# A change to a kernel

A Trainium2 kernel in raw Bass. Each change is traced through the code before it is run; then its result is given, and at the end why.

## The inputs

From the reference program:

~~~python
kernel_name = 'mk_xattn_seq_d1_seqx_r4_17b4b7'
_drawn_inputs = setup_inputs
def setup_inputs(seed: int=0):
    np.random.seed(seed)
    _w = jnp.asarray
    def _rec_inputs():
        import jax
        import jax.numpy as jnp
        _rk = jax.random.key(seed)
        x = -0.000719 + 1.001 * jax.random.normal(jax.random.fold_in(_rk, 1), (8, 512, 320), jnp.float32)
        _lenS = 512 - jax.random.randint(jax.random.fold_in(_rk, 7), (8,), 0, max(1, 512 // 4) + 1, jnp.int32)
        _lenS2 = 512 - jax.random.randint(jax.random.fold_in(_rk, 8), (8,), 0, max(1, 512 // 4) + 1, jnp.int32)
        _ctx_2048P = jax.random.normal(jax.random.fold_in(_rk, 11), (8, 16, 512), jnp.float32)
        _ctx_2048c = jax.random.dirichlet(jax.random.fold_in(_rk, 511), 0.3 * jnp.ones((16,), jnp.float32), (8, 512))
        _ctx_2048t = jnp.einsum('bsk,bkd->bsd', _ctx_2048c, _ctx_2048P)
        _ctx_2048t = _ctx_2048t * jax.lax.rsqrt(jnp.mean(jnp.square(_ctx_2048t)) + 1e-12) * 0.953939
        ctx_2048 = 0.00257118 + 0.99863 * (_ctx_2048t + 0.3 * jax.random.normal(jax.random.fold_in(_rk, 611), (8, 512, 512), jnp.float32))
        fside_S_0 = jax.random.uniform(jax.random.fold_in(_rk, 12), (512,), jnp.float32, 0.0, 0.999706)
        return (x, ctx_2048, fside_S_0)
    x, ctx_2048, fside_S_0 = _rec_inputs()
    def _L0_xattn_setup():
        import jax, jax.numpy as jnp
        import numpy as np
        HEADS = 20
        NUM_TOKENS = 4
        IP_SCALE = 1.0
        SEM_SCALE = 0.5
        RESCALE = 1.0
        EPS = 1e-12
        def _l2norm(x, axis=-1):
            n = jnp.sqrt(jnp.sum(x * x, axis=axis, keepdims=True))
            return x / jnp.maximum(n, EPS)
        key = jax.random.key(seed)
        ks = jax.random.split(key, 10)
        B, S, C = (2, 256, 320)
        T, E = (81, 512)
        inp = {'hidden_states': jax.random.normal(ks[0], (B, S, C), jnp.float32), 'encoder_hidden_states': jax.random.normal(ks[1], (B, T, E), jnp.float32), 'spatial_mask': jax.random.uniform(ks[2], (S,), jnp.float32), 'W_q': jax.random.normal(ks[3], (C, C), jnp.float32) * C ** (-0.5), 'W_k': jax.random.normal(ks[4], (E, C), jnp.float32) * E ** (-0.5), 'W_v': jax.random.normal(ks[5], (E, C), jnp.float32) * E ** (-0.5), 'W_k_ip': jax.random.normal(ks[6], (E, C), jnp.float32) * E ** (-0.5), 'W_v_ip': jax.random.normal(ks[7], (E, C), jnp.float32) * E ** (-0.5), 'W_out': jax.random.normal(ks[8], (C, C), jnp.float32) * C ** (-0.5), 'b_out': jnp.zeros((C,), jnp.float32)}
        return inp
    _L0_xattn_all = _L0_xattn_setup()
    _L0_xattn_in = {k: v for k, v in _L0_xattn_all.items() if k in ('W_q', 'W_k', 'W_v', 'W_k_ip', 'W_v_ip', 'W_out', 'b_out')}
    del _L0_xattn_all
    return {'x': x, 'ctx_2048': ctx_2048, 'fside_S_0': fside_S_0, 'L0_xattn_W_q': _L0_xattn_in['W_q'], 'L0_xattn_W_k': _L0_xattn_in['W_k'], 'L0_xattn_W_v': _L0_xattn_in['W_v'], 'L0_xattn_W_k_ip': _L0_xattn_in['W_k_ip'], 'L0_xattn_W_v_ip': _L0_xattn_in['W_v_ip'], 'L0_xattn_W_out': _L0_xattn_in['W_out'], 'L0_xattn_b_out': _L0_xattn_in['b_out']}
def setup_inputs(seed=0):
    import zlib
    import numpy as np
    out = dict(_drawn_inputs(seed))
    spreads = {'L0_xattn_b_out': (0.0, 0.1)}
    factors = {}
    for name, (base, spread) in spreads.items():
        noise = np.random.default_rng([zlib.crc32(name.encode()), seed]).standard_normal(out[name].shape)
        drawn = base * np.exp(spread * noise) if base else spread * noise
        out[name] = jnp.asarray(drawn.astype(out[name].dtype))
    for name, factor in factors.items():
        out[name] = (out[name] * factor).astype(out[name].dtype)
    return out
~~~

## The kernel

This version passes the check below. Parts that the changes do not touch are left out, as marked.

~~~python
import concourse.bass as bass
from concourse import mybir
from contextlib import ExitStack
def xattn_kernel(
    nc: bass.Bass,
    x: bass.AP,
    ctx: bass.AP,
    spatial_mask: bass.AP,
    w_q: bass.AP,
    w_k: bass.AP,
    w_v: bass.AP,
    w_k_ip: bass.AP,
# ... lines 13 to 16 left out
):
    fp32 = mybir.dt.float32
    fp16 = mybir.dt.float16
# ... lines 20 to 22 left out
    AX = mybir.AxisListType
    B, S, C = x.shape
    E = ctx.shape[2]
    N_IP = 4
    T = ctx.shape[1] - N_IP
# ... lines 28 to 33 left out
    P = 128
    ST = S // P
    TT = 4
    TP = T // TT
    ET = E // P
# ... lines 39 to 42 left out
    PROB_SCALE = 2.0 ** 14
    GRAM_TOP = 2.0 ** 14
    VW_PART = D + N_IP
    VCOLS = 2 * VW_PART + 1
    RCOLS = VW_PART + 1
    U_COLS = [T - TP * k for k in range(TT)]
    GH = [T * k for k in range(TT)]
    UL = [T * TT + sum(U_COLS[:k]) for k in range(TT)]
    U_ALL = T * TT + sum(U_COLS)
    PAIRS = [(0, 0), (1, 0), (2, 0), (0, 1), (1, 1), (0, 2)]
    KS = len(PAIRS) * D
    HEADS = B * H
    UNITS = HEADS * ST
# ... lines 56 to 64 stand in the diff
    u_parts = nc.dram_tensor("u_parts", [B, P, U_ALL], fp16).ap()
    stack = ExitStack()
    with stack:
        def sb(name, shape, dt):
            return stack.enter_context(nc.sbuf_tensor(name, shape, dt))
        def sem(name):
            return stack.enter_context(nc.semaphore(name))
        ident = sb("ident", [P, P], fp32)
        ident16 = sb("ident16", [P, P], fp16)
# ... lines 74 to 77 left out
        wq = sb("wq", [P, 2, NC, C], fp16)
        wkv = sb("wkv", [P, 2 * ET * (2 * C + N_IP)], fp16)
        wk = wkv[:, 0:2 * ET * C].rearrange("p (a e c) -> p a e c", a=2, e=ET)
        wvx = wkv[:, 2 * ET * C:].rearrange("p (a e c) -> p a e c", a=2, e=ET)
# ... lines 82 to 86 left out
        scale = sb("scale", [P, 4], fp32)
        kept_scale = sb("kept_scale", [P, B, 2], fp32)
        reduced = sb("reduced", [P, HEADS, ST, RCOLS], fp32)
        norms = sb("norms", [P, UNITS], fp32)
        x_sb = sb("x_sb", [P, 2, ST, C], fp32)
        u_sb = sb("u_sb", [P, 2, U_ALL], fp16)
        v_ring = sb("v_ring", [P, 2, GROUP, TT, VCOLS], fp16)
        probs = sb("probs", [P, PROB_RING, T], fp32)
        neg_max = sb("neg_max", [P, 4], fp32)
        exp_bias = sb("exp_bias", [P, 4], fp32)
        discard = sb("discard", [P, 2, E], fp32)
        out_raw = sb("out_raw", [P, 4, 2, VCOLS], fp32)
        v_sb = sb("v_sb", [P, H, TT, VCOLS], fp16)
# ... lines 100 to 107 stand in the diff
        q_full = work[:, 0:NC * S].rearrange("p (c s) -> p c s", c=NC)
        resid = work[:, NC * S:2 * NC * S].rearrange("p (r s) -> p r s", r=3)
        sem_parts = sb("sem_parts", [TP, 2, TT, N_IP], fp16)
        gram_hi2 = sb("gram_hi2", [TP, 2, T - TP], fp16)
# ... lines 112 to 128 left out
        ctx_t = carve(P, ET * T).bitcast(fp16).rearrange("p (a e t) -> p a e t", a=2, e=ET)
        x_t = carve(P, NC * S).bitcast(fp16).rearrange("p (a c s) -> p a c s", a=2, c=NC)
        wv_raw = carve(P, ET * C).rearrange("p (e c) -> p e c", e=ET)
        ipn_t = carve(P, ET * ALLIP).bitcast(fp16).rearrange("p (a e i) -> p a e i", a=2, e=ET)
# ... lines 133 to 137 left out
        over_probs = probs[:, :, :].rearrange("p s t -> p (s t)")
        wk_raw = over_probs[:, 0:ET * C].rearrange("p (e c) -> p e c", e=ET)
        wq_raw = over_probs[:, ET * C:(ET + NC) * C].rearrange("p (m c) -> p m c", m=NC)
        w_squares = [late[:, n * ET * C:(n + 1) * ET * C].rearrange("p (e c) -> p e c", c=C) for n in range(3)]
        ip_squares = late[0:ALLIP, 3 * ET * C:3 * ET * C + E]
        NS, U = 2 * ST * C, H * ST
        text = late[:, 0:NS].rearrange("p (a s c) -> p a s c", a=2, s=ST)
        square, root = (late[:, NS + n * UNITS:NS + (n + 1) * UNITS] for n in range(2))
        inv_sum = late[:, NS + 2 * UNITS:NS + 2 * UNITS + 2 * U].rearrange("p (a u) -> p a u", a=2)
# ... lines 147 to 151 left out
        ip_probs_t = sb("ip_probs_t", [96, 2, S], fp32)
        over_u = u_sb[:, :, :].rearrange("p a c -> p (a c)").bitcast(fp32)
        y_sb = over_u[:, 0:ST * C].rearrange("p (s c) -> p s c", s=ST)
        ip_probs = over_u[:, ST * C:ST * C + 2 * ST * HIP].rearrange("p (a s c) -> p a s c", a=2, s=ST)
        bank = [stack.enter_context(nc.psum_tensor(f"bank{j}", [P, 512], fp32)) for j in range(8)]
# ... lines 157 to 164 stand in the diff
        ip_weights_loaded = sem("ip_weights_loaded")
        wq_loaded = sem("wq_loaded")
        wq_padded = sem("wq_padded")
        wk_loaded = sem("wk_loaded")
# ... lines 169 to 208 left out
        values_loaded = [sem(f"values_loaded{n}") for n in range(2)]
        u_loaded = sem("u_loaded")
        flat_padded = sem("flat_padded")
        scores_filled = sem("scores_filled")
# ... lines 213 to 223 stand in the diff
        out_drained = sem("out_drained")
        head_reduced = sem("head_reduced")
        square_ready = sem("square_ready")
        root_ready = sem("root_ready")
# ... lines 228 to 260 left out
        CTX_COL, X_COL, Q_COL, K_COL = range(4)
        V_DOWN, SEM_DOWN = 2.0 ** -16, 2.0 ** -13
        IN_TOP = 2.0 ** 14
        GRAM_SCALE = GRAM_TOP / IN_TOP ** 2
# ... lines 265 to 270 left out
        def apart(eng):
            eng.sem_inc(unwatched, 1)
        def need(eng, signal, count):
            if not isinstance(count, int) or count > 0:
# ... lines 275 to 294 stand in the diff
            for a0, copies in ((0, 3), (3, 2), (5, 1)):
                eng.dma_start(q_ring[a0 * D:(a0 + copies) * D, n], q_parts[b, 0:copies, :, heads, :].rearrange("a d h s -> (a d) h s"))\
                   .then_inc(group_loaded[n], 16)
            for part, (a0, copies) in enumerate(((0, 3), (3, 2), (5, 1))):
                eng.dma_start(k_ring[a0 * D:(a0 + copies) * D, n],
                              k_parts[b, part, :, heads, :].unsqueeze(0).broadcast_to([copies, D, GROUP, T]))\
                   .then_inc(group_loaded[n], 16)
        def load_values(eng, b, i, n):
            eng.dma_start(v_ring[:, n].rearrange("p h k c -> p h (k c)"),
                          v_parts[b, bass.ds(i * GROUP, GROUP), :, :].rearrange("h p c -> p h c")).then_inc(values_loaded[n], 16)
        @block.sync
        def _(sp):
            x_in = x.rearrange("b (s p) c -> b p s c", p=P)
            def load_ctx(b):
                for k in range(TT):
                    sp.dma_start(ctx_sb[:, k, :], ctx[b, k * TP:k * TP + P, :]).then_inc(ctx_loaded, 16)
            sp.dma_start(x_sb[:, 0], x_in[0]).then_inc(x_loaded, 16)
            load_ctx(0)
            for b in range(B):
                sp.dma_start(ip_rows[b * N_IP:(b + 1) * N_IP, 0, :], ctx[b, T:T + N_IP, :]).then_inc(ip_loaded, 16)
            sp.dma_start(wk_ip, w_k_ip.rearrange("(e p) c -> p e c", p=P)).then_inc(ip_weights_loaded, 16)
            sp.dma_start(wv_ip, w_v_ip.rearrange("(e p) c -> p e c", p=P)).then_inc(ip_weights_loaded, 16)
            def store_batch(b):
                for t in range(2 * NC):
                    c0, cn = CT[t % NC]
                    sp.wait_ge(parts_split, R1 + 2 * NC * b + t + 1)
                    dst = (q_parts if t < NC else k_parts)[b].rearrange("a d h s -> (d h) a s")[c0:c0 + cn]
                    n = S if t < NC else T
                    sp.dma_start(dst, parts[0:cn, t, :, 0:n]).then_inc(parts_saved, 16)
                sp.wait_ge(sem_step, 2 * (b + 1))
                sp.dma_start(v_parts[b].rearrange("h p c -> p h c"), v_sb[:, :, :, :].rearrange("p h k c -> p h (k c)"))\
                  .then_inc(v_saved, 16)
                sp.wait_ge(bank_drained[GT_JOB[0]], use(GT_JOB, b))
                sp.wait_ge(bank_drained[G_JOB[-1][0]], use(G_JOB[-1], b))
                sp.dma_start(u_parts[b], u_sb[:, 1, :]).then_inc(u_saved, 16)
            def next_batch(b):
                sp.wait_ge(bank_filled[XT_JOB[-1][0]], use(XT_JOB[-1], b))
                sp.dma_start(x_sb[:, 0], x_in[b + 1]).then_inc(x_loaded, 16)
                sp.wait_ge(bank_filled[CT_JOB[-1][0]], use(CT_JOB[-1], b))
                load_ctx(b + 1)
                store_batch(b)
            sp.wait_ge(row_max_ready, 1)
            next_batch(0)
            with sp.Fori(1, B - 1) as b:
                next_batch(b)
            store_batch(B - 1)
            sp.wait_ge(parts_saved, 1 + 16 * 2 * NC * B)
            sp.wait_ge(v_saved, 1 + 16 * B)
            sp.wait_ge(u_saved, 1 + 16 * B)
            sp.wait_ge(bank_filled[IPS_JOB[0]], use(IPS_JOB, B - 1))
            for n in range(2):
                load_group(sp, 0, n, n)
                load_values(sp, 0, n, n)
            for par in range(2):
# ... lines 349 to 366 stand in the diff
                sp.dma_start(x_sb[:, par], x_in[b]).then_inc(x_reloaded[par], 16)
            out_v = out.rearrange("b (s p) c -> b p s c", p=P)
            def store_y(b):
                for s in range(ST):
                    sp.wait_ge(y_ready, ST * b + s + 1)
                    sp.dma_start(out_v[b, :, s, :], y_sb[:, s, :]).then_inc(y_stored, 16)
            load_x(0, 0)
            load_x(1, 1)
            with sp.Fori(0, B // 2 - 1) as pair:
# ... lines 376 to 380 left out
            sp.wait_ge(y_stored, 16 * ST * B)
        @block.gpsimd
        def _(pool):
            nc.gpsimd.memset(ident[:, :], 0.0).then_inc(consts_made, 1)
# ... lines 385 to 391 left out
            nc.gpsimd.memset(u_sb[:, 1, :], 0.0).then_inc(consts_made, 1)
            nc.gpsimd.memset(spreadmask[:, :, :], 0.0).then_inc(consts_made, 1)
            pool.wait_ge(consts_made, 10)
            nc.gpsimd.affine_select(out=ident[:, :], in_=ident[:, :], compare_op=ALU.not_equal, fill=1.0, base=0,
# ... lines 396 to 419 left out
            def batch(b, first):
                for t in range(2 * NC):
                    cn = CT[t % NC][1]
                    n = S if t < NC else T
                    pool.wait_ge(mid_split, 2 * NC * b + t + 1)
                    nc.gpsimd.tensor_tensor(parts[0:cn, t, 2, 0:n], resid[0:cn, t % R1, 0:n], parts[0:cn, t, 1, 0:n],
                                            ALU.subtract).then_inc(parts_split, 1)
                if first:
# ... lines 428 to 430 left out
                apart(pool)
# ... lines 432 to 435 left out
                apart(pool)
# ... lines 437 to 440 left out
            with pool.Fori(1, B) as b:
                batch(b, False)
            pool.wait_ge(kip_ready, B)
            block_diagonal(vip_bd, vip).then_inc(vip_bd_ready, 1)
# ... lines 445 to 458 stand in the diff
                raw = out_raw[:, 2 * slot:2 * slot + 2].rearrange("p a u c -> p (a u) c")
                nc.gpsimd.tensor_copy(reduced[:, g, :, VW_PART:RCOLS], raw[:, :, VCOLS - 1:VCOLS])
                nc.gpsimd.tensor_tensor(reduced[:, g, :, 0:VW_PART], raw[:, :, 0:VW_PART],
                                        raw[:, :, VW_PART:2 * VW_PART], ALU.add).then_inc(head_reduced, 1)
# ... lines 463 to 479 stand in the diff
            def step(b, par, free):
                if free:
                    pool.wait_ge(text_t_filled, (NC + 1) * (b - 1))
                    apart(pool)
                    apart(pool)
                pool.wait_ge(inv_sum_ready, b + 1)
                apart(pool)
                red_b = reduced[:, bass.ds(b * H, H), :, 0:D]
                inv_b = inv_sum[:, par, :].rearrange("p (h s) -> p h s", s=ST)
                nc.gpsimd.tensor_tensor(text[:, par].rearrange("p s (h d) -> p h s d", d=D), red_b,
                                        inv_b.unsqueeze(3).broadcast_to([P, H, ST, D]), ALU.mult)\
# ... lines 491 to 497 left out
        def _(act):
# ... lines 499 to 507 left out
            def scale_root(b):
                act.wait_ge(top_ready, b + 1)
                nc.scalar.activation(top[:, 1, :], top[:, 0, :], ACT.Sqrt, scale=IN_TOP ** -2).then_inc(top_root_ready, 1)
            act.wait_ge(w_top_ready, 1)
            nc.scalar.activation(w_top[:, 1, :], w_top[:, 0, :], ACT.Sqrt, scale=IN_TOP ** -2).then_inc(w_root_ready, 1)
# ... lines 513 to 517 left out
            def weight_first(w, raw, n):
                nc.scalar.activation(w[:, 0, :, 0:C], raw, ACT.Identity, scale=w_scale[:, n:n + 1]).then_inc(w_hi_split, 1)
            weight_first(wq, wq_raw, 2)
            def ip_tokens():
# ... lines 522 to 525 left out
                nc.scalar.activation(ipn_t[:, 0], bank[1][:, 0:ET * ALLIP].rearrange("p (e i) -> p e i", e=ET),
                                     ACT.Copy, scale=IN_TOP).then_inc(ipn_hi_split, 1)
                act.wait_ge(bank_drained[1], ip_use(1))
            def batch(b, first, last):
                act.wait_ge(bank_drained[SCALE_JOB[0]], use(SCALE_0, 0) if first else use(SCALE_JOB, b - 1))
                apart(act)
                for t in range(IN_TILES):
                    j = (XT_JOB + CT_JOB)[t]
                    act.wait_ge(bank_filled[j[0]], use(j, b))
                    if t < NC:
                        cn = CT[t][1]
                        nc.scalar.activation(x_t[0:cn, 0, t, :], bank[j[0]][0:cn, 0:S], ACT.Identity,
                                             scale=scale[0:cn, X_COL:X_COL + 1]).then_inc(in_hi_split, 1)
                    else:
                        nc.scalar.activation(ctx_t[:, 0, t - NC, :], bank[j[0]][:, 0:T], ACT.Identity,
                                             scale=scale[:, CTX_COL:CTX_COL + 1]).then_inc(in_hi_split, 1)
# ... lines 542 to 550 left out
                def middle(t):
# ... lines 552 to 554 left out
                    nc.scalar.activation(parts[0:cn, t, 1, 0:n], resid[0:cn, t % R1, 0:n], ACT.Copy).then_inc(mid_split, 1)
                act.wait_ge(parts_saved, 1 + 16 * 2 * NC * b)
                for t in range(2 * NC):
                    j, c0, cn = (Q_JOB + K_JOB)[t], *CT[t % NC]
                    act.wait_ge(bank_filled[j[0]], use(j, b))
                    if t < NC:
                        nc.scalar.activation(q_full[0:cn, t, :], bank[j[0]][0:cn, 0:S], ACT.Identity,
                                             scale=scale[0:cn, Q_COL:Q_COL + 1]).then_inc(q_full_ready, 1)
                        nc.scalar.activation(parts[0:cn, t, 0, 0:S], bank[j[0]][0:cn, 0:S], ACT.Identity,
                                             scale=scale[0:cn, Q_COL:Q_COL + 1]).then_inc(hi_split, 1)
                    else:
                        nc.scalar.activation(parts[0:cn, t, 0, 0:T], bank[j[0]][0:cn, 0:T], ACT.Identity,
                                             scale=scale[0:cn, K_COL:K_COL + 1]).then_inc(hi_split, 1)
# ... lines 568 to 573 left out
                for k in range(TT):
# ... lines 575 to 577 left out
                    nc.scalar.activation(v_k[:, :, 0:D], bank[j[0]][0:TP, 0:C].rearrange("p (h d) -> p h d", d=D), ACT.Copy,
                                         scale=V_DOWN)
                    nc.scalar.activation(sem_parts[:, 0, k, :], bank[j[0]][0:TP, C:C + N_IP], ACT.Copy,
                                         scale=SEM_DOWN).then_inc(v_hi_split, 1)
# ... lines 582 to 589 left out
                for k in range(TT):
                    j, n = G_JOB[k], U_COLS[k]
                    act.wait_ge(bank_filled[j[0]], use(j, b))
                    nc.scalar.activation(u_sb[0:TP, 1, GH[k] + k * TP:GH[k] + T], bank[j[0]][0:TP, 0:n], ACT.Copy,
                                         scale=GRAM_SCALE).then_inc(gram_hi_split, 1)
                    if n > TP:
                        if k >= 2:
                            act.wait_ge(bank_drained[G_JOB[k - 2][0]], use(G_JOB[k - 2], b))
                        nc.scalar.activation(gram_hi2[:, k % 2, 0:n - TP], bank[j[0]][0:TP, TP:n], ACT.Copy,
                                             scale=2.0 * GRAM_SCALE).then_inc(gram_hi2_split, 1)
# ... lines 600 to 602 left out
                for k in range(1, TT):
                    src = bank16(GT_JOB[0])[0:TP, GT_COL[k]:GT_COL[k] + k * P].rearrange("p (i t) -> p i t", t=P)[:, :, 0:TP]
                    last_copy = nc.scalar.activation(u_sb[0:TP, 1, GH[k]:GH[k] + k * TP].rearrange("p (i t) -> p i t", t=TP), src, ACT.Copy)
# ... lines 606 to 611 left out
            act.wait_ge(v_saved, 1 + 16 * B)
            act.wait_ge(u_saved, 1 + 16 * B)
            def shift(rnd, j):
                rnd, j = at(rnd, j)
                act.wait_ge(row_max_found, ROUND * rnd + j + 1)
# ... lines 617 to 648 stand in the diff
                    n = j // (ROUND // 2)
                    if j % (ROUND // 2) == LOAD_AT and not (first and n == 0) and not (last and n == 1):
                        free = 1 - n
                        act.wait_ge(scores_filled, ROUND * rnd + n * ROUND // 2)
                        act.wait_ge(unit_done, ROUND * rnd + n * ROUND // 2)
# ... lines 654 to 656 left out
                    if j == 15 and half == 0 and u_par is not None:
                        act.wait_ge(quad_filled, ROUND * rnd)
                        act.dma_start(u_sb[:, u_par, :], u_parts[b + 1]).then_inc(u_loaded, 16)
            units(0, 0, 0, None, True, False)
            units(1, 0, 1, None, False, False)
            with act.Fori(0, B // 2 - 1) as pair:
                for par in range(2):
                    for half in range(2):
                        units(4 * pair + 2 + 2 * par + half, 2 * pair + 1 + par, half, par, False, False)
# ... lines 666 to 671 stand in the diff
            nc.scalar.activation(root, square, ACT.Sqrt).then_inc(root_ready, 1)
            def ip_exps(b):
                act.wait_ge(ip_fused, b + 1)
                nc.scalar.activation(ip_exp, fused, ACT.Exp, scale=SEM_SCALE).then_inc(ip_exp_ready, 1)
            def step(b, par):
                for c, (c0, cn) in enumerate(CT):
                    act.wait_ge(text_t_filled, (NC + 1) * b + c + 1)
                    nc.scalar.activation(text_t[0:cn, par, c, :], bank[c][0:cn, 0:S], ACT.Copy).then_inc(text_t_ready, 1)
                act.wait_ge(text_t_filled, (NC + 1) * b + NC + 1)
                nc.scalar.activation(ip_probs_t[0:HIP, par, :], bank[NC][0:HIP, 0:S], ACT.Copy).then_inc(text_t_ready, 1)
            ip_exps(0)
            for b in range(B):
                act.wait_ge(vw_filled, b + 1)
                nc.scalar.activation(vw[0:HIP, b, :], bank[b][0:HIP, 0:C], ACT.Copy).then_inc(vw_ready, 1)
# ... lines 686 to 693 left out
        def _(dve):
            def squares(b):
                for n_done, k in enumerate([*range(TT, TT + ST), *range(TT)]):
# ... lines 697 to 703 left out
                    nc.vector.scalar_tensor_tensor(discard[0:pn, k % 2, 0:n], a, 1.0, a, ALU.mult, ALU.mult,
                                                   accum_out=sumsq[0:pn, k:k + 1]).then_inc(sumsq_ready, 1)
                dve.wait_ge(sumsq_ready, (TT + ST) * (b + 1))
                nc.vector.tensor_reduce(row_max[0:TP, 0:1], sumsq[0:TP, 0:TT], AX.X, ALU.max)
                nc.vector.tensor_reduce(row_max[:, 1:2], sumsq[:, TT:TT + ST], AX.X, ALU.max).then_inc(row_max_ready, 1)
# ... lines 709 to 722 left out
            def spread_scales(job, job_b, b):
# ... lines 724 to 726 left out
                nc.vector.tensor_copy(scale[:, :], bank[job[0]][:, 0:4]).then_inc(bank_drained[job[0]], 1)
# ... lines 728 to 731 left out
            for n, raw, loaded, count in ((2, wq_raw, wq_loaded, 32), (0, wk_raw, wk_loaded, 16), (1, wv_raw, wv_loaded, 16)):
                dve.wait_ge(loaded, count)
                nc.vector.scalar_tensor_tensor(w_squares[n][:, 0:raw.shape[1], :], raw, 1.0, raw, ALU.mult, ALU.mult,
                                               accum_out=w_sums[:, n:n + 1]).then_inc(w_sums_ready, 1)
            dve.wait_ge(ip_loaded, 16 * B)
            nc.vector.scalar_tensor_tensor(ip_squares, ip_rows[:, 0, :], 1.0, ip_rows[:, 0, :], ALU.mult, ALU.mult,
                                           accum_out=ip_stat[:, 0:1]).then_inc(ip_step, 1)
# ... lines 739 to 746 left out
            nc.vector.tensor_scalar(w_top[:, 2, 0:1], w_top[:, 1, 0:1], SCALE, None, ALU.mult).then_inc(w_row_ready, 1)
            nc.vector.tensor_scalar(w_top[:, 2, 1:2], w_top[:, 1, 1:2], 1.0 / V_DOWN, None, ALU.mult).then_inc(w_row_ready, 1)
# ... lines 749 to 753 left out
            def weight_rest(w, raw, col, nth):
                dve.wait_ge(w_hi_split, nth)
                nc.vector.scalar_tensor_tensor(w[:, 1, :, 0:C], raw, w_scale[:, col:col + 1], w[:, 0, :, 0:C], ALU.mult,
                                               ALU.subtract).then_inc(w_split, 1)
            weight_rest(wq, wq_raw, 2, 1)
            def ip_norms():
# ... lines 760 to 764 left out
                nc.vector.scalar_tensor_tensor(ip_stat[:, 4:5], ip_stat[:, 0:1], ip_stat[:, 3:4], ip_stat[:, 2:3], ALU.mult,
                                               ALU.add).then_inc(ip_step, 1)
                dve.wait_ge(ip_step, 4)
                nc.vector.tensor_scalar(ip_stat[:, 5:6], ip_stat[:, 4:5], 0.5, EPS, ALU.mult, ALU.max).then_inc(ip_step, 1)
# ... lines 769 to 771 left out
                nc.vector.tensor_scalar(ip_rows[:, 1, :], ip_rows[:, 0, :], ip_stat[:, 6:7], None, ALU.mult).then_inc(ip_step, 1)
            def ip_tokens():
                dve.wait_ge(ipn_hi_split, 1)
                nc.vector.scalar_tensor_tensor(ipn_t[:, 1], bank[1][:, 0:ET * ALLIP].rearrange("p (e i) -> p e i", e=ET), IN_TOP,
                                               ipn_t[:, 0], ALU.mult, ALU.subtract).then_inc(bank_drained[1], 1)
# ... lines 777 to 788 left out
            def batch(b, first, last):
                for t in range(IN_TILES):
                    j = (XT_JOB + CT_JOB)[t]
                    dve.wait_ge(in_hi_split, IN_TILES * b + t + 1)
                    if t < NC:
                        cn = CT[t][1]
                        nc.vector.scalar_tensor_tensor(x_t[0:cn, 1, t, :], bank[j[0]][0:cn, 0:S], scale[0:cn, X_COL:X_COL + 1],
                                                       x_t[0:cn, 0, t, :], ALU.mult, ALU.subtract).then_inc(bank_drained[j[0]], 1)
                    else:
                        nc.vector.scalar_tensor_tensor(ctx_t[:, 1, t - NC, :], bank[j[0]][:, 0:T], scale[:, CTX_COL:CTX_COL + 1],
                                                       ctx_t[:, 0, t - NC, :], ALU.mult, ALU.subtract).then_inc(bank_drained[j[0]], 1)
# ... lines 800 to 817 left out
                for k in range(TT):
# ... lines 819 to 824 left out
                    nc.vector.scalar_tensor_tensor(sem_parts[:, 1, k, :], bank[j[0]][0:TP, C:C + N_IP], SEM_DOWN,
                                                   sem_parts[:, 0, k, :], ALU.mult, ALU.subtract).then_inc(bank_drained[j[0]], 1)
                    if k == 1 and not last:
                        squares(b + 1)
                def gram(k):
                    j, n = G_JOB[k], U_COLS[k]
                    full = bank[j[0]]
                    dve.wait_ge(gram_hi_split, TT * b + k + 1)
                    if n > TP:
                        dve.wait_ge(gram_hi2_split, (TT - 1) * b + k + 1)
                        nc.vector.scalar_tensor_tensor(u_sb[0:TP, 1, UL[k] + TP:UL[k] + n], full[0:TP, TP:n], 2.0 * GRAM_SCALE,
                                                       gram_hi2[:, k % 2, 0:n - TP], ALU.mult, ALU.subtract)
                    nc.vector.scalar_tensor_tensor(u_sb[0:TP, 1, UL[k]:UL[k] + TP], full[0:TP, 0:TP], GRAM_SCALE,
                                                   u_sb[0:TP, 1, GH[k] + k * TP:GH[k] + (k + 1) * TP],
                                                   ALU.mult, ALU.subtract).then_inc(bank_drained[j[0]], 1)
# ... lines 840 to 852 left out
                    gram(k)
            batch(0, True, False)
            with dve.Fori(1, B - 1) as b:
                batch(b, False, False)
# ... lines 857 to 892 stand in the diff
            dve.wait_ge(late_loaded, 16 * (1 + B))
            dve.wait_ge(root_ready, 1)
            fused3 = fused.rearrange("p (u n) -> p u n", n=N_IP)
            exp3 = ip_exp.rearrange("p (u n) -> p u n", n=N_IP)
# ... lines 897 to 900 left out
            def elem(b, par, free):
                step = ELEM * b
                done = [0]
                def then(ins):
                    ins.then_inc(elem_step, 1)
                    done[0] += 1
                    dve.wait_ge(elem_step, step + done[0])
                sums = reduced[:, bass.ds(b * H, H), :, RCOLS - 1].rearrange("p h s -> p (h s)")
                if free:
                    dve.wait_ge(text_ready, b - 1)
                    apart(dve)
                then(nc.vector.reciprocal(inv_sum[:, par, :], sums))
                nc.vector.tensor_scalar(inv_sum[:, par, :], inv_sum[:, par, :], kept_scale[:, b, 0:1], None, ALU.mult)\
                  .then_inc(inv_sum_ready, 1)
                guard, inv_guard, ratio, twice, least, norm_b, inv_norm = norm_tmp
                root_b, square_b = root[:, bass.ds(b * U, U)], square[:, bass.ds(b * U, U)]
                then(nc.vector.tensor_scalar(guard, root_b, 1e-18, None, ALU.max))
                then(nc.vector.reciprocal(inv_guard, guard))
                then(nc.vector.tensor_tensor(ratio, square_b, inv_guard, ALU.mult))
                then(nc.vector.tensor_tensor(twice, ratio, guard, ALU.add))
                then(nc.vector.tensor_scalar(least, sums, kept_scale[:, b, 1:2], EPS * SEM_SCALED, ALU.mult, ALU.mult))
# ... lines 922 to 928 left out
                nc.vector.tensor_tensor(fused3, fused3, over_tokens(stat), ALU.subtract).then_inc(ip_fused, 1)
# ... lines 930 to 937 left out
                nc.vector.tensor_tensor(ip_probs[:, par].rearrange("p s (h n) -> p h s n", n=N_IP),
                                        exp3.rearrange("p (h s) n -> p h s n", s=ST),
                                        stat.rearrange("p (h s) -> p h s", s=ST).unsqueeze(3).broadcast_to([P, H, ST, N_IP]),
                                        ALU.mult).then_inc(ip_probs_ready, 1)
# ... lines 942 to 963 left out
        def _(pe):
# ... lines 965 to 1009 left out
            def batch(b, first, last_batch):
# ... lines 1011 to 1097 left out
                for k in range(1, TT):
                    for i in range(k):
                        last = nc.tensor.transpose(bank16(GT_JOB[0])[0:TP, GT_COL[k] + i * P:GT_COL[k] + i * P + TP],
                                                   u_sb[0:TP, 1, GH[i] + k * TP:GH[i] + (k + 1) * TP], ident16[0:TP, 0:TP])
# ... lines 1102 to 1106 left out
            for j in range(8):
                pe.wait_ge(bank_drained[j], end_of_phase1(j))
            def scores(rnd, j):
                rnd, j = at(rnd, j)
# ... lines 1111 to 1146 stand in the diff
            with pe.Fori(0, B // 2 - 1) as pair:
                for par in range(2):
                    pe.wait_ge(u_loaded, 16 * (2 * pair + par + 2))
                    apart(pe)
# ... lines 1151 to 1153 left out
            units(ROUNDS - 2, 1, False)
            units(ROUNDS - 1, 1, True)
            pe.wait_ge(wout_loaded, 32)
            pe.wait_ge(vip_bd_ready, 1)
            for b in range(B):
                if b == Y_BANK:
                    pe.wait_ge(norms_done, UNITS)
# ... lines 1161 to 1165 left out
            def text_transposes(b, par, free):
# ... lines 1167 to 1169 left out
                for c, (c0, cn) in enumerate(CT):
                    for s in range(ST):
                        last = nc.tensor.transpose(bank[c][0:cn, s * P:(s + 1) * P], text[:, par, s, c0:c0 + cn], ident[:, :])
# ... lines 1173 to 1218 left out
~~~

## The check

Each version is built for the chip and then run in the instruction-level simulator with its race detector on. The run must end, and the outputs must be finite and agree with the reference within bounds. A version can fail by a data race, a semaphore race, a deadlock, NaN or inf, wrong values, a read of memory that it has not written, or a refusal by the build. The simulator fills memory that was never written with NaN and refuses most reads of bytes that still belong to an earlier tile. The race detector takes semaphore waits and drains, with what follows from them, as order. Queue order serves between TensorE's matmuls and transposes, except in the row-tile case below; on another engine it does not order a compute instruction's write after an earlier compute instruction's read, whatever the distance. It also counts as data races, when nothing orders them, two engines on one PSUM bank and 32-partition quadrant, reads included; two matmuls from different row tiles of one tiling mode into one bank and quadrant; and two Pool instructions in which different Q7 cores both read or both write the same 16 partitions, the cores being counted from each operand's start partition. A wait on an engine's compute instruction covers its earlier compute instructions. Most reads of SBUF or PSUM bytes last written under another tensor's name are refused, padding included.

## Change 1, to the kernel above

~~~diff
--- before.py
+++ after.py
@@ -56,9 +56,9 @@
     GROUP = 5
     ROUND = 2 * GROUP * ST
     ROUNDS = UNITS // ROUND
-    LEAD = 6
-    PROB_RING, FLAT_RING, TURNED_RING = 10, 4, 8
-    POOL_LO = (0, 2, 4, 6)
+    LEAD, T_LEAD = 8, 3
+    PROB_RING, RING = 10, 4
+    PAIRS_PER_ROUND = ROUND // 2
     q_parts = nc.dram_tensor("q_parts", [B, 3, D, H, S], bf16).ap()
     k_parts = nc.dram_tensor("k_parts", [B, 3, D, H, T], bf16).ap()
     v_parts = nc.dram_tensor("v_parts", [B, H, P, TT * VCOLS], fp16).ap()
@@ -100,8 +100,12 @@
         work = sb("work", [P, 2 * NC * S], fp32)
         late = sb("late", [P, 2 * NC * 3 * S // 2], fp32)
         parts = late[:, :].bitcast(bf16).rearrange("p (t a s) -> p t a s", t=2 * NC, a=3)
-        turned = late[:, 0:TURNED_RING * 2 * TT * P // 2].bitcast(fp16).rearrange("p (r a k s) -> p r a k s", r=TURNED_RING, a=2, k=TT)
-        flat = wkv[:, 0:FLAT_RING * 2 * TT * P].rearrange("p (r a k t) -> p r a k t", r=FLAT_RING, a=2, k=TT)
+        late16 = late[:, :].bitcast(fp16)
+        t_end = RING * 2 * TT * P
+        turned = late16[:, 0:t_end].rearrange("p (r a k s) -> p r a k s", r=RING, a=2, k=TT)
+        probs_hi, probs_lo = (late16[0:TP, t_end + n * 2 * S:t_end + (n + 1) * 2 * S].rearrange("p (r s) -> p r s", r=2) for n in range(2))
+        half_hi = late16[:, t_end + 4 * S:t_end + 4 * S + RING * T].rearrange("p (r t) -> p r t", r=RING)
+        flat = wkv[:, 0:RING * 2 * TT * P].rearrange("p (r a k t) -> p r a k t", r=RING, a=2, k=TT)
         q_ring = work[0:KS, 0:2 * GROUP * S // 2].bitcast(bf16).rearrange("p (n h s) -> p n h s", n=2, h=GROUP)
         k_ring = x_sb[0:KS, :, :, :].rearrange("p r s c -> p (r s c)")[:, 0:2 * GROUP * T // 2].bitcast(bf16)\
             .rearrange("p (n h t) -> p n h t", n=2, h=GROUP)
@@ -157,8 +161,7 @@
         def bank16(j):
             return bank[j][:, :].bitcast(fp16)
         GT_COL = [0, 0, P, 3 * P]
-        S_BANK, Y_BANK, O_BANK = 0, 2, 6
-        S_BANKS, Y_BANKS = 2, 4
+        S_BANK, PT_BANK, Y_BANK, O_BANK = 0, 2, 4, 6
         consts_made = sem("consts_made")
         unwatched = sem("unwatched")
         ip_loaded = sem("ip_loaded")
@@ -213,11 +216,15 @@
         row_max_found = sem("row_max_found")
         bias_ready = sem("bias_ready")
         probs_ready = sem("probs_ready")
+        flat_hi_ready = sem("flat_hi_ready")
+        flat_lo_ready = sem("flat_lo_ready")
+        turned_landed = [sem(f"turned_landed{r}") for r in range(RING)]
+        half_ready = sem("half_ready")
+        probs_t_filled = sem("probs_t_filled")
         hi_ready = sem("hi_ready")
-        dve_lo_ready = sem("dve_lo_ready")
-        pool_lo_ready = sem("pool_lo_ready")
-        turned_landed = [sem(f"turned_landed{r}") for r in range(TURNED_RING)]
-        weight_ready = sem("weight_ready")
+        lo_ready = sem("lo_ready")
+        odd_weight_ready = sem("odd_weight_ready")
+        even_weight_ready = sem("even_weight_ready")
         quad_filled = sem("quad_filled")
         unit_done = sem("unit_done")
         norms_done = sem("norms_done")
@@ -275,20 +282,15 @@
                 eng.wait_ge(signal, count)
         def at(rnd, j):
             return rnd + j // ROUND, j % ROUND
-        def by_pool(j):
-            return j % 8 in POOL_LO
-        POOL_LOS = [sum(by_pool(i) for i in range(j)) for j in range(ROUND + 1)]
-        def lo_made(eng, rnd, j):
+        def nth(rnd, j):
             rnd, j = at(rnd, j)
-            if by_pool(j):
-                need(eng, pool_lo_ready, POOL_LOS[ROUND] * rnd + POOL_LOS[j] + 1)
-            else:
-                need(eng, dve_lo_ready, (ROUND - POOL_LOS[ROUND]) * rnd + j - POOL_LOS[j] + 1)
+            return PAIRS_PER_ROUND * rnd + j // 2
         def landed(eng, rnd, j):
             rnd, j = at(rnd, j)
-            need(eng, turned_landed[j % TURNED_RING], 16 * (ROUND // TURNED_RING * rnd + j // TURNED_RING + 1))
+            r = j // 2 % RING
+            need(eng, turned_landed[r], 16 * (PAIRS_PER_ROUND // RING * rnd + j // 2 // RING + 1))
         def flat_rows(j):
-            return flat[:, j % FLAT_RING]
+            return flat[:, j // 2 % RING]
         block = stack.enter_context(nc.Block())
         def load_group(eng, b, i, n):
             heads = bass.ds(i * GROUP, GROUP)
@@ -349,18 +351,17 @@
                 sp.dma_start(u_sb[:, par, :], u_parts[par]).then_inc(u_loaded, 16)
             sp.wait_ge(flat_padded, 1)
             def turn(rnd, j):
-                sp.wait_ge(hi_ready, ROUND * rnd + j + 1)
+                sp.wait_ge(flat_lo_ready, nth(rnd, j) + 1)
                 apart(sp)
-                lo_made(sp, rnd, j)
+                need(sp, unit_done, ROUND * rnd + j + 1 - 2 * RING)
                 apart(sp)
-                need(sp, unit_done, ROUND * rnd + j + 1 - TURNED_RING)
-                apart(sp)
-                sp.dma_start_transpose(turned[:, j % TURNED_RING].rearrange("p a k s -> p (a k) s"),
-                                       flat_rows(j).rearrange("p a k t -> p (a k t)")).then_inc(turned_landed[j % TURNED_RING], 16)
-            for j in range(ROUND):
+                r = j // 2 % RING
+                sp.dma_start_transpose(turned[:, r].rearrange("p a k s -> p (a k) s"),
+                                       flat[:, r].rearrange("p a k t -> p (a k t)")).then_inc(turned_landed[r], 16)
+            for j in range(1, ROUND, 2):
                 turn(0, j)
             with sp.Fori(1, ROUNDS) as rnd:
-                for j in range(ROUND):
+                for j in range(1, ROUND, 2):
                     turn(rnd, j)
             sp.wait_ge(scores_filled, UNITS)
             def load_x(b, par):
@@ -445,14 +446,19 @@
             pool.wait_ge(scores_filled, 1)
             nc.gpsimd.memset(flat[:, :, :, :, TP:P], 0.0).then_inc(flat_padded, 1)
             def remainder(rnd, j):
-                pool.wait_ge(hi_ready, ROUND * rnd + j + 1)
+                pool.wait_ge(flat_hi_ready, nth(rnd, j) + 1)
                 rows = flat_rows(j)
                 nc.gpsimd.tensor_tensor(rows[:, 1, :, 0:TP], probs[:, j % PROB_RING, :].rearrange("p (k t) -> p k t", k=TT),
-                                        rows[:, 0, :, 0:TP], ALU.subtract).then_inc(pool_lo_ready, 1)
-            def weigh(rnd, j):
-                lo_made(pool, rnd, j)
+                                        rows[:, 0, :, 0:TP], ALU.subtract).then_inc(flat_lo_ready, 1)
+            def weigh_odd(rnd, j):
+                pool.wait_ge(flat_lo_ready, nth(rnd, j) + 1)
                 own = probs[:, at(rnd, j)[1] % PROB_RING, :].rearrange("p (k t) -> p k t", k=TT)
-                nc.gpsimd.tensor_tensor(own, own, flat_rows(j)[:, 1, :, 0:TP], ALU.add).then_inc(weight_ready, 1)
+                nc.gpsimd.tensor_tensor(own, own, flat_rows(at(rnd, j)[1])[:, 1, :, 0:TP], ALU.add).then_inc(odd_weight_ready, 1)
+            def weigh_even(rnd, j):
+                pool.wait_ge(half_ready, nth(rnd, j) + 1)
+                pool.wait_ge(probs_t_filled, nth(rnd, j) + 1)
+                own = probs[:, at(rnd, j)[1] % PROB_RING, :]
+                nc.gpsimd.tensor_tensor(own, own, half_hi[:, at(rnd, j)[1] // 2 % RING, :], ALU.subtract).then_inc(even_weight_ready, 1)
             def reduce_head(g, slot):
                 pool.wait_ge(out_drained, 2 * g + 2)
                 apart(pool)
@@ -463,17 +469,20 @@
             REDUCE_AT = LEAD + 1 + ST - 1
             def units(rnd, first):
                 for j in range(ROUND):
-                    if by_pool(j):
+                    if j % 2 == 1:
                         remainder(rnd, j)
-                    if not (first and j < 2):
-                        weigh(rnd, j - 2)
+                        if not (first and j < 2):
+                            weigh_odd(rnd, j - 2)
+                    elif not (first and j < 6):
+                        weigh_even(rnd, j - 6)
                     if j % ST == REDUCE_AT % ST and not (first and j < REDUCE_AT):
                         reduce_head(ROUND // ST * rnd + (j - REDUCE_AT) // ST, (j - REDUCE_AT) // ST % 2)
             units(0, True)
             with pool.Fori(1, ROUNDS) as rnd:
                 units(rnd, False)
-            weigh(ROUNDS, -2)
-            weigh(ROUNDS, -1)
+            weigh_odd(ROUNDS, -1)
+            for j in (-6, -4, -2):
+                weigh_even(ROUNDS, j)
             for g in range(HEADS - 1 - (REDUCE_AT - ST) // ST, HEADS):
                 reduce_head(g, g % 2)
             pool.wait_ge(head_reduced, HEADS)
@@ -617,32 +626,50 @@
                 nc.scalar.activation(exp_bias[:, j % 4:j % 4 + 1], neg_max[:, j % 4:j % 4 + 1], ACT.Copy, bias=LOG_SCALE)\
                   .then_inc(bias_ready, 1)
             def exp(rnd, j):
-                act.wait_ge(bias_ready, ROUND * rnd + j + 1)
+                if j % 2 == 1:
+                    act.wait_ge(bias_ready, nth(rnd, j) + 1)
+                else:
+                    act.wait_ge(row_max_found, ROUND * rnd + j + 1)
                 need(act, norms_done, ROUND * rnd + j + 1 - PROB_RING)
-                nc.scalar.activation(probs[:, j % PROB_RING, :], bank[S_BANK + j % S_BANKS][:, 0:T], ACT.Exp,
-                                     bias=exp_bias[:, j % 4:j % 4 + 1]).then_inc(probs_ready, 1)
-            def hi(rnd, j, first):
+                bias = exp_bias if j % 2 == 1 else neg_max
+                nc.scalar.activation(probs[:, j % PROB_RING, :], bank[S_BANK + j % 2][:, 0:T], ACT.Exp,
+                                     bias=bias[:, j % 4:j % 4 + 1]).then_inc(probs_ready, 1)
+            def flat_hi(rnd, j, first):
                 act.wait_ge(probs_ready, ROUND * rnd + j + 1)
-                if not (first and j < FLAT_RING):
-                    landed(act, rnd, j - FLAT_RING)
-                    need(act, weight_ready, ROUND * rnd + j + 1 - FLAT_RING)
+                if not (first and j < 2 * RING):
+                    landed(act, rnd, j - 2 * RING)
+                    need(act, odd_weight_ready, nth(rnd, j) + 1 - RING)
                 nc.scalar.activation(flat_rows(j)[:, 0, :, 0:TP], probs[:, j % PROB_RING, :].rearrange("p (k t) -> p k t", k=TT),
-                                     ACT.Copy).then_inc(hi_ready, 1)
+                                     ACT.Copy).then_inc(flat_hi_ready, 1)
+            def halve(rnd, j):
+                act.wait_ge(probs_ready, ROUND * rnd + j + 1)
+                need(act, even_weight_ready, nth(rnd, j) + 1 - RING)
+                nc.scalar.activation(half_hi[:, j // 2 % RING, :], probs[:, j % PROB_RING, :], ACT.Copy, scale=0.5)\
+                  .then_inc(half_ready, 1)
+            def hi(rnd, j):
+                act.wait_ge(probs_t_filled, nth(rnd, j) + 1)
+                rnd, j = at(rnd, j)
+                need(act, unit_done, ROUND * rnd + j - 3)
+                r = j // 2 % 2
+                nc.scalar.activation(probs_hi[:, r, :], bank[PT_BANK + r][0:TP, 0:S], ACT.Copy, scale=PROB_SCALE)\
+                  .then_inc(hi_ready, 1)
             def drain_out(g, pair, slot):
                 act.wait_ge(unit_done, ST * g + 2 * pair + 2)
                 need(act, head_reduced, g - 1)
                 nc.scalar.activation(out_raw[:, 2 * slot + pair].rearrange("p u c -> p (u c)"),
                                      bank[O_BANK + pair][:, 0:2 * VCOLS], ACT.Copy).then_inc(out_drained, 1)
             DRAIN_AT = LEAD
-            LOAD_AT = 9
+            LOAD_AT, HI_AT = 9, 5
             def units(rnd, b, half, u_par, first, last):
                 for j in range(ROUND):
-                    if first and j == 0:
-                        shift(0, 0)
+                    if j % 2 == 1 and not (first and j < HI_AT):
+                        hi(rnd, j - HI_AT)
                     exp(rnd, j)
-                    if not (last and j == ROUND - 1):
+                    if j % 2 == 0:
                         shift(rnd, j + 1)
-                    hi(rnd, j, first)
+                        halve(rnd, j)
+                    else:
+                        flat_hi(rnd, j, first)
                     if j % 2 == (DRAIN_AT + 1) % 2 and not (first and j < DRAIN_AT + 1):
                         g, st = (j - DRAIN_AT) // ST, (j - DRAIN_AT) % ST
                         drain_out(ROUND // ST * rnd + g, st // 2, g % 2)
@@ -666,6 +693,8 @@
             units(ROUNDS - 2, B - 1, 0, None, False, False)
             units(ROUNDS - 1, B - 1, 1, None, False, True)
             for u in range(UNITS - DRAIN_AT, UNITS):
+                if u % 2 == 0 and u >= UNITS - HI_AT + 1:
+                    hi(ROUNDS, u - UNITS)
                 if u % 2 == 1:
                     drain_out(u // ST, u % ST // 2, u // ST % 2)
             act.wait_ge(square_ready, 1)
@@ -857,36 +886,37 @@
             batch(B - 1, False, True)
             def row_maximum(rnd, j):
                 dve.wait_ge(scores_filled, ROUND * rnd + j + 1)
-                need(dve, bias_ready, ROUND * rnd + j - 3)
-                nc.vector.tensor_reduce(neg_max[:, j % 4:j % 4 + 1], bank[S_BANK + j % S_BANKS][:, 0:T], AX.X, ALU.max, negate=True)\
+                need(dve, probs_ready, ROUND * rnd + j - 3)
+                nc.vector.tensor_reduce(neg_max[:, j % 4:j % 4 + 1], bank[S_BANK + j % 2][:, 0:T], AX.X, ALU.max, negate=True)\
                   .then_inc(row_max_found, 1)
             def norm(rnd, j):
+                dve.wait_ge(odd_weight_ready if j % 2 == 1 else even_weight_ready, nth(rnd, j) + 1)
                 rnd, j = at(rnd, j)
                 v = ROUND * rnd + j
                 dve.wait_ge(quad_filled, v + 1)
-                dve.wait_ge(weight_ready, v + 1)
                 own = probs[:, j % PROB_RING, :]
-                nc.vector.scalar_tensor_tensor(own, bank[Y_BANK + j % Y_BANKS][:, 0:T], 1.0, own, ALU.mult, ALU.mult,
-                                               accum_out=norms[:, bass.ds(v, 1)]).then_inc(norms_done, 1)
+                nc.vector.scalar_tensor_tensor(own, bank[Y_BANK + j % 2][:, 0:T], 1.0 if j % 2 == 1 else 2.0 * PROB_SCALE, own,
+                                               ALU.mult, ALU.mult, accum_out=norms[:, bass.ds(v, 1)]).then_inc(norms_done, 1)
             def lo(rnd, j):
-                rnd, j = at(rnd, j)
-                dve.wait_ge(hi_ready, ROUND * rnd + j + 1)
-                rows = flat_rows(j)
-                nc.vector.tensor_tensor(rows[:, 1, :, 0:TP], probs[:, j % PROB_RING, :].rearrange("p (k t) -> p k t", k=TT),
-                                        rows[:, 0, :, 0:TP], ALU.subtract).then_inc(dve_lo_ready, 1)
+                dve.wait_ge(hi_ready, nth(rnd, j) + 1)
+                r = at(rnd, j)[1] // 2 % 2
+                nc.vector.scalar_tensor_tensor(probs_lo[:, r, :], bank[PT_BANK + r][0:TP, 0:S], PROB_SCALE, probs_hi[:, r, :],
+                                               ALU.mult, ALU.subtract).then_inc(lo_ready, 1)
+            LO_AT = 6
             def units(rnd, first):
                 for j in range(ROUND):
                     row_maximum(rnd, j)
                     if not (first and j < LEAD + 1):
                         norm(rnd, j - LEAD - 1)
-                    if not (first and j == 0) and not by_pool((j - 1) % ROUND):
-                        lo(rnd, j - 1)
+                    if j % 2 == 0 and not (first and j < LO_AT):
+                        lo(rnd, j - LO_AT)
             units(0, True)
             with dve.Fori(1, ROUNDS) as rnd:
                 units(rnd, False)
-            lo(ROUNDS, -1)
-            for j in range(-LEAD - 1, 0):
-                norm(ROUNDS, j)
+            for j in range(LEAD + 1):
+                norm(ROUNDS, j - LEAD - 1)
+                if j % 2 == 0 and j < LO_AT:
+                    lo(ROUNDS, j - LO_AT)
             dve.wait_ge(head_reduced, HEADS)
             dve.wait_ge(norms_done, UNITS)
             nc.vector.tensor_scalar(square, norms[:, :], 0.0, SQUARE_SCALE, ALU.max, ALU.mult).then_inc(square_ready, 1)
@@ -1111,36 +1141,52 @@
                 n, h, st = j // (GROUP * ST), j // ST % GROUP, j % ST
                 if j % (GROUP * ST) == 0:
                     pe.wait_ge(group_loaded[n], 16 * 6 * (rnd + 1))
-                need(pe, probs_ready, ROUND * rnd + j + 1 - S_BANKS)
-                nc.tensor.matmul(bank[S_BANK + j % S_BANKS][:, 0:T], q_ring[:, n, h, st * P:(st + 1) * P], k_ring[:, n, h, :],
+                need(pe, probs_ready, ROUND * rnd + j - 1)
+                nc.tensor.matmul(bank[S_BANK + j % 2][:, 0:T], q_ring[:, n, h, st * P:(st + 1) * P], k_ring[:, n, h, :],
                                  start=True, stop=True).then_inc(scores_filled, 1)
-            def unit(rnd, j, par, ahead):
+            def transposes(rnd, j):
+                rnd, j = at(rnd, j)
+                pe.wait_ge(probs_ready, ROUND * rnd + j + 1)
+                need(pe, lo_ready, nth(rnd, j) - 1)
+                for k in range(TT):
+                    last = nc.tensor.transpose(bank[PT_BANK + j // 2 % 2][0:TP, k * P:(k + 1) * P],
+                                               probs[:, j % PROB_RING, k * TP:(k + 1) * TP], ident[:, :])
+                last.then_inc(probs_t_filled, 1)
+            def unit(rnd, j, par, last):
                 n, h, st = j // (GROUP * ST), j // ST % GROUP, j % ST
-                y, o = bank[Y_BANK + j % Y_BANKS][:, 0:T], bank[O_BANK + st // 2][:, (st % 2) * VCOLS:(st % 2 + 1) * VCOLS]
-                both = turned[0:TP, j % TURNED_RING]
-                if ahead:
+                y, o = bank[Y_BANK + st % 2][:, 0:T], bank[O_BANK + st // 2][:, (st % 2) * VCOLS:(st % 2 + 1) * VCOLS]
+                if not (last and j + LEAD >= ROUND):
                     scores(rnd, j + LEAD)
+                if (j + T_LEAD) % 2 == 0 and not (last and j + T_LEAD >= ROUND):
+                    transposes(rnd, j + T_LEAD)
                 if j % (GROUP * ST) == 0:
                     pe.wait_ge(values_loaded[n], 16 * (rnd + 1))
-                landed(pe, rnd, j)
-                need(pe, norms_done, ROUND * rnd + j + 1 - Y_BANKS)
+                if j % 2 == 1:
+                    landed(pe, rnd, j)
+                    both = [turned[0:TP, j // 2 % RING, a] for a in range(2)]
+                else:
+                    pe.wait_ge(lo_ready, nth(rnd, j) + 1)
+                    both = [a[:, j // 2 % 2, :].rearrange("p (k s) -> p k s", k=TT) for a in (probs_hi, probs_lo)]
+                need(pe, norms_done, ROUND * rnd + j - 1)
                 if st % 2 == 0:
                     need(pe, out_drained, ROUND // 2 * rnd + j // 2 - 1)
                 for k in range(TT):
-                    hi_k = both[:, 0, k, :]
+                    hi_k = both[0][:, k, :]
                     nc.tensor.matmul(o, hi_k, v_ring[0:TP, n, h, k, :], start=(k == 0), stop=False)
                     nc.tensor.matmul(y, hi_k, u_sb[0:TP, par, GH[k]:GH[k] + T], start=(k == 0), stop=False)
-                    last = nc.tensor.matmul(y[:, k * TP:T], hi_k, u_sb[0:TP, par, UL[k]:UL[k] + U_COLS[k]], start=False,
+                    done = nc.tensor.matmul(y[:, k * TP:T], hi_k, u_sb[0:TP, par, UL[k]:UL[k] + U_COLS[k]], start=False,
                                             stop=(k == TT - 1))
-                last.then_inc(quad_filled, 1)
+                done.then_inc(quad_filled, 1)
                 for k in range(TT):
-                    last = nc.tensor.matmul(o, both[:, 1, k, :], v_ring[0:TP, n, h, k, :], start=False, stop=(k == TT - 1))
-                last.then_inc(unit_done, 1)
+                    done = nc.tensor.matmul(o, both[1][:, k, :], v_ring[0:TP, n, h, k, :], start=False, stop=(k == TT - 1))
+                done.then_inc(unit_done, 1)
             def units(rnd, par, last):
                 for j in range(ROUND):
-                    unit(rnd, j, par, not last or j + LEAD < ROUND)
+                    unit(rnd, j, par, last)
             for j in range(LEAD):
                 scores(0, j)
+            for j in range(0, T_LEAD, 2):
+                transposes(0, j)
             pe.wait_ge(u_loaded, 32)
             units(0, 0, False)
             units(1, 0, False)
~~~

### Trace

1. Hunks in order.
- Constants: LEAD 8, T_LEAD 3, RING 4, PROB_RING 10, PAIRS_PER_ROUND 20. ROUND is 40, ROUNDS 16, UNITS 640, T 508, TP 127, S 512.
- `late` views: `turned` shrinks to 4 slots; `probs_hi`, `probs_lo` (2 slots) and `half_hi` (4 slots) are new. `flat` keeps its size.
- Banks: S 0-1, PT 2-3, Y 4-5, O 6-7. Semaphores are renamed, 11 replaced by 11.
- `nth`, `landed`, `flat_rows` count pairs.
- SP: `turn` for odd j only. Pool: `remainder`, `weigh_odd`, `weigh_even`. ACT: unscaled even `exp`, plus `flat_hi`, `halve`, `hi`. DVE: `norm` with two scalars, `lo` from PSUM. PE: `transposes`, two sources in `unit`.

2. Space and views. `late` holds 4608 fp32, which is 9216 fp16. `turned` takes 0-4096, `probs_hi` 4096-5120, `probs_lo` 5120-6144, `half_hi` 6144-8176. Nothing overlaps or overruns, and all are views of one tensor, so the name rule is met. Could `halve` at unit 0 hit `parts` still being stored? It follows `probs_ready`, hence scores, hence `group_loaded`, whose DMAs are issued after `sp.wait_ge(parts_saved, 1 + 16 * 2 * NC * B)`. That wait closes it.

3. End of the phase: `square` and `root` lie over `probs_lo` and `half_hi`. DVE waits `head_reduced, HEADS`, which implies every drain and every unit; its norms waited for every weight. The readers are finished. `text` follows later still.

4. Operands. `transpose` takes fp32 [128,127] with a [128,128] identity into [127,128]; four fill columns 0-512 of one bank, so `hi` reads only written columns. `lo` has one PSUM input and one SBUF input. Pool touches SBUF only. Stationary and moving operands of `unit` are all fp16.

5. Score banks and bias. `scores` v needs `probs_ready >= v-1`, so exp v-2 has left the bank. Even `exp` waits `row_max_found` itself; odd waits `bias_ready` n+1, and `shift` runs once per odd j, so n+1 is the right count (j=1: 1; j=39: 20). Is rewriting `neg_max[j%4]` safe? `row_maximum` needs `probs_ready >= v-3`, so exp v-4 is complete, whether it read `neg_max` directly or through `exp_bias`. The same chain orders `shift` v after exp v-4's read of `exp_bias`, so ACT queue order is not relied on.

6. Transposed pairs. Pair n uses PT bank n%2. `transposes` needs `lo_ready >= n-1`, so pair n-2 was read by `lo`, and `lo` waited for `hi`. ACT and DVE never meet in that bank. `hi` overwrites slot n%2 of `probs_hi` after `unit_done >= v-3`, meaning unit v-4 finished; `lo` follows `hi_ready`. PE waits `lo_ready` n+1, which covers `hi` as well. First trips: transposes 0 and 2 before the units, 4 inside unit 1. At the end unit 35 emits 38, and unit 37 skips 40. None is missed.

7. The `probs` slot, j%10. Even readers are `halve`, `transposes` and `weigh_even`; the last waits both `half_ready` and `probs_t_filled`. Odd readers are `flat_hi` and `remainder`, and `weigh_odd` waits `flat_lo_ready`. `norm` waits the weight and `quad_filled`; `exp` waits `norms_done >= v-9`. Each rewrite is ordered.

8. `flat` and `turned`. `flat_hi` n waits the landing of pair n-4 and `odd_weight_ready >= n-3`. For round 1, j=1: `landed(1,-7)` gives (0,33), r=0, count 16*(0+4+1)=80. Slot 0 serves pairs 0,4,8,12,16, five of them: right. `remainder` inherits those waits. `turn` needs `unit_done >= v-7`, so unit v-8 has read the slot; that unit waited for the landing, so two DMAs never share one semaphore in flight. The Trainium skill's DMA page says only the full 16 means landed, and the waits use whole sixteens.

9. `half_hi`: `halve` n needs `even_weight_ready >= n-3`, so pair n-4's reader finished.

10. Arithmetic. Odd: weight p+lo against y = hi·G. Even: 2·PROB_SCALE·(p − fp16(p/2)) = PROB_SCALE·(2p − hi), the same quantity at the scale of its own y. Is subnormal rounding in `half_hi` harmful? The error is at most about 2^-25 with the row maximum at 1, negligible. `hi` peaks at 2^14, inside fp16. Sums carry PROB_SCALE through hi and lo in the even path, and the factor that `bias=LOG_SCALE` gives in the odd path.

11. Deadlock, middle trip. ACT at step j+5 runs `hi(j)`, needing transposes j, ahead of unit j-3. That needs unit j-4, hence lo(j-4) at DVE step j+2, hence hi(j-4) at ACT step j+1: earlier. The preface `scores(j+5)` needs exp(j+3): earlier. Unit j-4 needs norm(j-6), DVE step j+3, whose weight is at Pool step j. Pool's `reduce_head` at step j needs the drain of unit j-9, at ACT step j-1. `drain_out` of unit J-8 at step J needs lo(J-9), DVE step J-3. Every edge points backwards.

12. Tails. ACT's loop ends with hi 34 and drain 31 of the round; the tail runs drain 633, drain 635, hi 636, drain 637, hi 638, drain 639. DVE's tail runs norm 31, lo 34, norm 32, norm 33, lo 36, norm 34, norm 35, lo 38, then norms 36-39. hi 636 stands behind unit 635, which needs norm 633, and that precedes lo 36. Drain 637 needs unit 637, which needs norm 635, ahead of lo 38. Head 157's reduction waits drains up to unit 631, done in the loop. Pool's tail covers 39, 34, 36, 38 and heads 157-159. It ends.

13. `reduce_head`: REDUCE_AT is 12; in round 1 j=0 gives g=10-3=7, slot 1, matching g%2. `drain_out` at j=9 gives head 0, pair 0.

14. After the units, `if b == Y_BANK` now waits at b=4. Are banks 0-3 free earlier? Unit 639's landing covers exp 639, and unit 638's `lo_ready` 320 covers banks 2 and 3. Lines 1161-1165, probably for the O banks, are left out.

15. LOAD_AT 9: `unit_done` up to unit J-10 is behind the drain of J-8 at that same step; the group is needed by the scores issued in unit base+12. This closes.

16. Weighing. No fault was found in the printed lines. The riskiest new access is `lo` and `transposes` sharing PT banks 2-3, closed by `need(pe, lo_ready, nth(rnd, j) - 1)`. What remains uncertain is the omitted code. The forecast is a pass.

Verdict before the run: it passes the check (chance of passing: 84 in 100).

### Result

The version deadlocked.

~~~text
DeadlockException: Deadlock detected!
simulate(): machine quiescent with 37 timeline(s) still parked — deadlock:
  core 0 I-1832: parked on SemWait { wait: SyncWait { sync_type: semaphore, id: 178, ant_name: Some("probs_t_filled"), wait_mode: sem_ge_imm, wait_value: Some(1), wait_reg: None }, receive_overhead_ns: 8 }
  core 0 I-252: parked on SemWait { wait: SyncWait { sync_type: semaphore, id: 172, ant_name: Some("flat_lo_ready"), wait_mode: sem_ge_imm, wait_value: Some(3), wait_reg: None }, receive_overhead_ns: 0 }
  core 0 I-7021: parked on SemWait { wait: SyncWait { sync_type: semaphore, id: 179, ant_name: Some("hi_ready"), wait_mode: sem_ge_imm, wait_value: Some(1), wait_reg: None }, receive_overhead_ns: 7 }
[cut]
~~~

## Trying a fix

The printed part of the message, which is cut, fits one cycle in the first round. ACT at step 5 runs `hi(rnd, j - HI_AT)` before `exp(5)`, and that `hi` of unit 0 waits `probs_t_filled >= 1`. PE issues `transposes(0, 0)` only after the whole loop of `scores`. `scores(0, 7)` needs `probs_ready >= 6`, hence exp 5. DVE's `lo` of unit 0 therefore waits `hi_ready >= 1`, and SP's `turn(0, 5)` waits `flat_lo_ready >= 3`, since `flat_hi(5)` never runs. The added prologue loop `for j in range(0, T_LEAD, 2):` behind scores 7 sets it off. A repair has to issue each early transpose where the steady loop does, after `scores` of t+5. Moving it in PE's prologue leaves ACT's order and every bank count alone.

~~~diff
--- before.py
+++ after.py
@@ -1186,6 +1186,7 @@
             for j in range(LEAD):
                 scores(0, j)
-            for j in range(0, T_LEAD, 2):
-                transposes(0, j)
+                t = j - (LEAD - T_LEAD)
+                if t >= 0 and t % 2 == 0:
+                    transposes(0, t)
             pe.wait_ge(u_loaded, 32)
             units(0, 0, False)
~~~

Transposes 0 now follow scores 5, which need only exp 3, so `hi` 0 can finish before exp 5. Transposes 2 follow scores 7, which need exp 5, and `hi` 2 runs at ACT step 7. Transposes 4 stay in unit 1, so all counts keep their order. Both early calls use different, free PT banks. The remaining risk is a race or deadlock in later rounds or the left-out tail that the early stop hid; recounting the printed waits showed none. Chance of passing: 85 in 100.

The patched version passed the check.

The run confirms that the patch ends the deadlock, and that no race or wrong value lay behind it in the check; the patched version was not run on a chip. It cures the fault: only PE's first set of transposes moves, to the place behind the scores that `unit` gives it. No wait is added, and `LEAD`, `T_LEAD` and the whole change stay. No second place in the printed lines needs mending. The steady loop's place is one that works, not the only one, as the sentence that begins "A repair has to" has it: transposes 0 behind score 6, which needs only exp 4, would break this cycle too.

## Why change 1 failed

The rule that decides the case is in the code's waits: an engine issues its stream in order, so a wait also waits for every wait that stands ahead of the instruction that raises its semaphore. `transposes(0, 0)` itself needs only exp 0, but behind score 7 it needed exp 5 too. Before the change PE issued no transposes of `probs`, and ACT's `hi` waited for ACT's own `probs_ready`, so the printed code had no such edge. The same cycle would hang a chip (not run).

The trace in hindsight. Step 6 wrote "First trips: transposes 0 and 2 before the units" and checked only that none was missing; it did not set them against the eight scores ahead of them. Step 11, "Deadlock, middle trip", traced the steady state alone, where `unit` issues scores j+8 and then transposes j+3 and the edges do point backwards. Step 12 checked the tails, so the start of the phase was the one part left without a deadlock check.

Step 16 then found no fault in the printed lines and left the doubt to the omitted code, although the whole cycle stands in printed lines. The wait it named, on `lo_ready`, orders the reuse of the PT banks and does not bear on the first transposes.

Printed code that shows it: `for j in range(LEAD)` followed by `transposes(0, j)`, the count `j - 1` in `scores`, and `hi` placed before `exp` in ACT's loop with HI_AT 5. Counting `probs_ready` up to ACT's step 5 gives 5 against the 6 that score 7 needs. The patched version restores the steady loop's order there.

To carry over. When a software pipeline gains a stage or a longer lead, trace the prologue by hand on every engine past the new stage's first wait. Nothing that the prologue issues ahead of an instruction may need work that waits, directly or through other engines, for that instruction. Keeping the steady loop's interleaving is a simple order to try first, and it still has to be traced.
